# First version of a hand-synchronised raw kernel: four selective-scan layers over interleaved tile pairs, then a top-1 eight-expert FFN, each with a residual and a layernorm

A Trainium2 kernel in raw Bass, reviewed for correctness before it was run.

## The reference

~~~python
import numpy as np
import jax
import jax.numpy as jnp
def _softmax(x, axis=-1):
    return jax.nn.softmax(x, axis=axis)
def _gelu(x):
    return jax.nn.gelu(x, approximate=True)
def _silu(x):
    return jax.nn.silu(x)
def _sigmoid(x):
    return jax.nn.sigmoid(x)
def _layernorm(x, axis=-1, eps=1e-05):
    m = jnp.mean(x, axis=axis, keepdims=True)
    v = jnp.var(x, axis=axis, keepdims=True)
    return (x - m) / jnp.sqrt(v + eps)
def _scatter_add(tgt, idx, src, axis=0):
    return tgt.at[idx].add(src)
def _segment_sum(src, seg, n):
    return jax.ops.segment_sum(src, seg, n)
kernel_name = 'mk_seq_postln_d1_jaxref_r8_36794d'
def setup_inputs(seed: int=0):
    np.random.seed(seed)
    _w = jnp.asarray
    def _L0_attn_setup():
        import jax, jax.numpy as jnp
        import numpy as np
        N_LAYERS = 4
        D_MODEL = 128
        D_INNER = 256
        D_STATE = 16
        D_CONV = 4
        DT_RANK = 64
        BATCH = 2
        SEQLEN = 64
        def _silu(v):
            return v * jax.nn.sigmoid(v)
        def _causal_conv(u, w, b):
            up = jnp.pad(u, ((0, 0), (D_CONV - 1, 0), (0, 0)))
            k = w.T[:, None, :]
            out = jax.lax.conv_general_dilated(up, k, window_strides=(1,), padding='VALID', dimension_numbers=('NWC', 'WIO', 'NWC'), feature_group_count=D_INNER)
            return out + b
        def _mamba_layer(x, wi, cw, cb, wx, wdt, bdt, Alog, Dp, wo):
            xz = jnp.einsum('bld,ed->ble', x, wi)
            u, z = jnp.split(xz, 2, axis=-1)
            u = _silu(_causal_conv(u, cw, cb))
            x_dbl = jnp.einsum('bld,ed->ble', u, wx)
            dt = x_dbl[..., :DT_RANK]
            Bm = x_dbl[..., DT_RANK:DT_RANK + D_STATE]
            Cm = x_dbl[..., DT_RANK + D_STATE:]
            delta = jax.nn.softplus(jnp.einsum('blr,dr->bld', dt, wdt) + bdt)
            A = -jnp.exp(Alog)
            dA = jnp.exp(jnp.einsum('bld,dn->bldn', delta, A))
            dBu = jnp.einsum('bld,bln->bldn', delta * u, Bm)
            def step(h, inp):
                dA_t, dBu_t, C_t = inp
                h = dA_t * h + dBu_t
                y = jnp.einsum('bdn,bn->bd', h, C_t)
                return (h, y)
            h0 = jnp.zeros((x.shape[0], D_INNER, D_STATE), x.dtype)
            _, ys = jax.lax.scan(step, h0, (dA.transpose(1, 0, 2, 3), dBu.transpose(1, 0, 2, 3), Cm.transpose(1, 0, 2)))
            y = ys.transpose(1, 0, 2) + u * Dp
            y = y * _silu(z)
            return jnp.einsum('bld,ed->ble', y, wo)
        key = jax.random.key(seed)
        ks = jax.random.split(key, 8)
        s = 0.02
        x = jax.random.normal(ks[0], (BATCH, SEQLEN, D_MODEL), jnp.float32)
        in_proj_w = jax.random.normal(ks[1], (N_LAYERS, 2 * D_INNER, D_MODEL), jnp.float32) * s
        conv_w = jax.random.normal(ks[2], (N_LAYERS, D_INNER, D_CONV), jnp.float32) * 0.1
        conv_b = jnp.zeros((N_LAYERS, D_INNER), jnp.float32)
        x_proj_w = jax.random.normal(ks[3], (N_LAYERS, DT_RANK + 2 * D_STATE, D_INNER), jnp.float32) * s
        dt_proj_w = jax.random.normal(ks[4], (N_LAYERS, D_INNER, DT_RANK), jnp.float32) * DT_RANK ** (-0.5)
        dt = jnp.exp(jax.random.uniform(ks[5], (N_LAYERS, D_INNER), jnp.float32) * (np.log(0.1) - np.log(0.001)) + np.log(0.001))
        dt_proj_b = jnp.log(jnp.expm1(dt))
        A_log = jnp.log(jnp.broadcast_to(jnp.arange(1, D_STATE + 1, dtype=jnp.float32), (N_LAYERS, D_INNER, D_STATE)))
        D = jnp.ones((N_LAYERS, D_INNER), jnp.float32)
        out_proj_w = jax.random.normal(ks[6], (N_LAYERS, D_MODEL, D_INNER), jnp.float32) * s
        return dict(x=x, in_proj_w=in_proj_w, conv_w=conv_w, conv_b=conv_b, x_proj_w=x_proj_w, dt_proj_w=dt_proj_w, dt_proj_b=dt_proj_b, A_log=A_log, D=D, out_proj_w=out_proj_w)
    _L0_attn_in = _L0_attn_setup()
    def _L0_ffn_setup():
        import jax, jax.numpy as jnp
        import numpy as np
        B, S, H, FFN, E = (2, 256, 128, 512, 8)
        key = jax.random.key(seed)
        k0, k1, k2, k3 = jax.random.split(key, 4)
        return {'hidden_states': jax.random.normal(k0, (B, S, H), dtype=jnp.float32), 'Wr': jax.random.normal(k1, (H, E), dtype=jnp.float32) * 0.02, 'br': jnp.zeros((E,), dtype=jnp.float32), 'W1': jax.random.normal(k2, (E, H, FFN), dtype=jnp.float32) * 0.02, 'W2': jax.random.normal(k3, (E, FFN, H), dtype=jnp.float32) * 0.02}
    _L0_ffn_in = _L0_ffn_setup()
    _d = {'L0_attn_x': _L0_attn_in['x'], 'L0_attn_in_proj_w': _L0_attn_in['in_proj_w'], 'L0_attn_conv_w': _L0_attn_in['conv_w'], 'L0_attn_conv_b': _L0_attn_in['conv_b'], 'L0_attn_x_proj_w': _L0_attn_in['x_proj_w'], 'L0_attn_dt_proj_w': _L0_attn_in['dt_proj_w'], 'L0_attn_dt_proj_b': _L0_attn_in['dt_proj_b'], 'L0_attn_A_log': _L0_attn_in['A_log'], 'L0_attn_D': _L0_attn_in['D'], 'L0_attn_out_proj_w': _L0_attn_in['out_proj_w'], 'L0_ffn_Wr': _L0_ffn_in['Wr'], 'L0_ffn_br': _L0_ffn_in['br'], 'L0_ffn_W1': _L0_ffn_in['W1'], 'L0_ffn_W2': _L0_ffn_in['W2']}
    _x0 = _d['L0_attn_x']
    _d['L0_attn_x'] = jax.random.normal(jax.random.fold_in(jax.random.key(seed), 1), (32, 256, 128), dtype=_x0.dtype)
    del _x0
    return _d
def reference(L0_attn_x, L0_attn_in_proj_w, L0_attn_conv_w, L0_attn_conv_b, L0_attn_x_proj_w, L0_attn_dt_proj_w, L0_attn_dt_proj_b, L0_attn_A_log, L0_attn_D, L0_attn_out_proj_w, L0_ffn_Wr, L0_ffn_br, L0_ffn_W1, L0_ffn_W2):
    def _L0_attn_ref(x, in_proj_w, conv_w, conv_b, x_proj_w, dt_proj_w, dt_proj_b, A_log, D, out_proj_w):
        import jax, jax.numpy as jnp
        import numpy as np
        N_LAYERS = 4
        D_MODEL = 128
        D_INNER = 256
        D_STATE = 16
        D_CONV = 4
        DT_RANK = 64
        BATCH = 2
        SEQLEN = 64
        def _silu(v):
            return v * jax.nn.sigmoid(v)
        def _causal_conv(u, w, b):
            up = jnp.pad(u, ((0, 0), (D_CONV - 1, 0), (0, 0)))
            k = w.T[:, None, :]
            out = jax.lax.conv_general_dilated(up, k, window_strides=(1,), padding='VALID', dimension_numbers=('NWC', 'WIO', 'NWC'), feature_group_count=D_INNER)
            return out + b
        def _mamba_layer(x, wi, cw, cb, wx, wdt, bdt, Alog, Dp, wo):
            xz = jnp.einsum('bld,ed->ble', x, wi)
            u, z = jnp.split(xz, 2, axis=-1)
            u = _silu(_causal_conv(u, cw, cb))
            x_dbl = jnp.einsum('bld,ed->ble', u, wx)
            dt = x_dbl[..., :DT_RANK]
            Bm = x_dbl[..., DT_RANK:DT_RANK + D_STATE]
            Cm = x_dbl[..., DT_RANK + D_STATE:]
            delta = jax.nn.softplus(jnp.einsum('blr,dr->bld', dt, wdt) + bdt)
            A = -jnp.exp(Alog)
            dA = jnp.exp(jnp.einsum('bld,dn->bldn', delta, A))
            dBu = jnp.einsum('bld,bln->bldn', delta * u, Bm)
            def step(h, inp):
                dA_t, dBu_t, C_t = inp
                h = dA_t * h + dBu_t
                y = jnp.einsum('bdn,bn->bd', h, C_t)
                return (h, y)
            h0 = jnp.zeros((x.shape[0], D_INNER, D_STATE), x.dtype)
            _, ys = jax.lax.scan(step, h0, (dA.transpose(1, 0, 2, 3), dBu.transpose(1, 0, 2, 3), Cm.transpose(1, 0, 2)))
            y = ys.transpose(1, 0, 2) + u * Dp
            y = y * _silu(z)
            return jnp.einsum('bld,ed->ble', y, wo)
        for i in range(N_LAYERS):
            x = _mamba_layer(x, in_proj_w[i], conv_w[i], conv_b[i], x_proj_w[i], dt_proj_w[i], dt_proj_b[i], A_log[i], D[i], out_proj_w[i])
        return x
    def _L0_ffn_ref(hidden_states, Wr, br, W1, W2):
        import jax, jax.numpy as jnp
        import numpy as np
        B, S, H, FFN, E = (2, 256, 128, 512, 8)
        b, s, h = hidden_states.shape
        x = hidden_states.reshape(-1, h)
        route = jax.nn.sigmoid(x @ Wr + br)
        max_prob = jnp.max(route, axis=1, keepdims=True)
        max_ind = jnp.argmax(route, axis=1)
        out = jnp.zeros_like(x)
        n_experts = Wr.shape[1]
        for e in range(n_experts):
            mask = (max_ind == e)[:, None].astype(x.dtype)
            y = jax.nn.gelu(x @ W1[e], approximate=False) @ W2[e]
            out = out + mask * y
        out = out * max_prob
        return out.reshape(b, s, h)
    x = L0_attn_x
    x = _layernorm(x + _L0_attn_ref(x, L0_attn_in_proj_w, L0_attn_conv_w, L0_attn_conv_b, L0_attn_x_proj_w, L0_attn_dt_proj_w, L0_attn_dt_proj_b, L0_attn_A_log, L0_attn_D, L0_attn_out_proj_w), axis=-1)
    x = _layernorm(x + _L0_ffn_ref(x, L0_ffn_Wr, L0_ffn_br, L0_ffn_W1, L0_ffn_W2), axis=-1)
    return x
_drawn_inputs = setup_inputs
def setup_inputs(seed=0):
    import zlib
    import numpy as np
    out = dict(_drawn_inputs(seed))
    spreads = {'L0_attn_conv_b': (0.0, 0.1), 'L0_attn_D': (1.0, 0.2), 'L0_ffn_br': (0.0, 0.273)}
    factors = {}
    for name, (base, spread) in spreads.items():
        noise = np.random.default_rng([zlib.crc32(name.encode()), seed]).standard_normal(out[name].shape)
        drawn = base * np.exp(spread * noise) if base else spread * noise
        out[name] = jnp.asarray(drawn.astype(out[name].dtype))
    for name, factor in factors.items():
        out[name] = (out[name] * factor).astype(out[name].dtype)
    return out
~~~

## The kernel

A first version; none has passed the check yet.

The kernel runs the whole post-norm layer on one core. Sixteen 512-token tiles pass in interleaved pairs through four selective-scan layers, so that projection, convolution and softplus of step s+1 overlap the sixteen state scans of step s. B and C rows are split into three bf16 parts and broadcast over partitions by selector matmuls; the decay stays in PSUM with zeroed sequence-start columns, and the state sum accumulates on TensorE through an identity. A second phase normalises the residual, routes each token to one expert, runs all experts under a mask, and normalises and stores the result.

~~~python
from contextlib import ExitStack
import numpy as np
import concourse.bass as bass
from concourse import mybir
ALU = mybir.AluOpType
ACT = mybir.ActivationFunctionType
F32 = mybir.dt.float32
BF16 = mybir.dt.bfloat16
AX_X = mybir.AxisListType.X
P = 128
LAYERS, D_MODEL, D_INNER, D_STATE, D_CONV, DT_RANK = 4, 128, 256, 16, 4, 64
SEQ = 256
T = 512
SPT = T // SEQ
BLK = T // P
HALVES = D_INNER // P
EXPERTS, FFN = 8, 512
FCH = FFN // P
EPS = 1e-5
STEPS_PER_PAIR = 2 * LAYERS
BC = 2 * D_STATE
PARTS = 3
SIGMOID_ONE = float(25 * np.log(2.0))
def layer_stack_moe(nc, x, w_in, w_bc, w_dt, w_delta, w_out, chan, a_log, sel, ident, w_r, b_r, w1, w2, out):
    tiles = x.shape[0] * x.shape[1] // T
    steps = tiles * LAYERS
    x_t = x.rearrange("s (b p) d -> (s b) p d", p=P).rearrange("(t b) p d -> t p b d", b=BLK)
    out_t = out.rearrange("s (b p) d -> (s b) p d", p=P).rearrange("(t b) p d -> t p b d", b=BLK)
    with ExitStack() as ctx:
        def sb(name, shape, dt=F32):
            return ctx.enter_context(nc.sbuf_tensor(name, shape, dt))
        def bank(name):
            return ctx.enter_context(nc.psum_tensor(name, [P, 512], F32))
        def sem(name):
            return ctx.enter_context(nc.semaphore(name))
        w_in_sb = sb("w_in_sb", [P, LAYERS, 2 * D_INNER])
        w_bc_sb = sb("w_bc_sb", [P, LAYERS, HALVES, PARTS * BC])
        w_dt_sb = sb("w_dt_sb", [P, LAYERS, HALVES, DT_RANK])
        w_delta_sb = sb("w_delta_sb", [DT_RANK, LAYERS, D_INNER])
        w_out_sb = sb("w_out_sb", [P, LAYERS, HALVES, D_MODEL])
        chan_sb = sb("chan_sb", [P, LAYERS, HALVES, D_CONV + 3])
        a_sb = sb("a_sb", [P, LAYERS * HALVES * D_STATE])
        a_exp = sb("a_exp", [P, LAYERS * HALVES * D_STATE])
        sel_sb = sb("sel_sb", [PARTS * BC, BC, P], BF16)
        ident_sb = sb("ident_sb", [P, P])
        w_r_sb = sb("w_r_sb", [P, EXPERTS])
        b_r_sb = sb("b_r_sb", [P, EXPERTS])
        w1_sb = sb("w1_sb", [P, EXPERTS, FFN])
        w2_sb = sb("w2_sb", [P, EXPERTS, FCH, D_MODEL])
        residual = sb("residual", [P, tiles * BLK, D_MODEL])
        x_stage = sb("x_stage", [P, 2, BLK, D_MODEL])
        layer_in = sb("layer_in", [P, 2, T])
        conv = sb("conv", [P, HALVES, T])
        u = sb("u", [P, 2, HALVES, T])
        z_gate = sb("z_gate", [P, 2, HALVES, T])
        bc_rest = sb("bc_rest", [PARTS * BC, T])
        bc_mid = sb("bc_mid", [PARTS * BC, T], BF16)
        bc_parts = sb("bc_parts", [PARTS * BC, 2, T], BF16)
        dt_rows = sb("dt_rows", [DT_RANK, T])
        sp_exp = sb("sp_exp", [P, HALVES, T])
        sp_relu = sb("sp_relu", [P, HALVES, T])
        delta = sb("delta", [P, 2, HALVES, T])
        du = sb("du", [P, 2, HALVES, T])
        dbu = sb("dbu", [P, 2, HALVES * T])
        h_state = sb("h_state", [P, 2, HALVES * T])
        c_bcast = sb("c_bcast", [P, 2, T])
        ch = sb("ch", [P, 2, HALVES, T])
        y_skip = sb("y_skip", [P, HALVES, T])
        gated = sb("gated", [P, HALVES, T])
        warm = sb("warm", [P, 1])
        ps_b, ps_c, ps_da0, ps_da1, ps_y0, ps_y1, ps_j0, ps_j1 = [bank(f"ps{i}") for i in range(8)]
        ps_da, ps_y = [ps_da0, ps_da1], [ps_y0, ps_y1]
        x1 = u
        x1_t = layer_in
        hid = sb("hid", [P, 2, FCH, T])
        moe = conv
        ln_stats = sb("ln_stats", [P, 2, BLK, 6])
        ln_mv = sb("ln_mv", [P, 2, BLK, 2])
        ln_rstd = sb("ln_rstd", [P, 2, BLK])
        var_eps = sb("var_eps", [P, 2, BLK])
        minus_half = sb("minus_half", [P, BLK])
        lg = sb("lg", [P, BLK, EXPERTS])
        lg_max = sb("lg_max", [P, BLK])
        rank = sb("rank", [P, BLK, EXPERTS])
        prio = sb("prio", [P, BLK, EXPERTS])
        mask = sb("mask", [P, 2, BLK, EXPERTS])
        prob_t = sb("prob_t", [P, BLK])
        prob = sb("prob", [P, 2, BLK])
        names = ["w_loaded", "moe_loaded", "x_loaded", "zeroed", "a_neg", "a_ready",
                 "in_mm", "out_mm", "u_mm", "z_mm", "bc_mm", "dt_mm", "delta_mm",
                 "b_ready", "c_ready", "y_mm",
                 "in_ready", "conv_init", "conv_tap", "conv_done",
                 "u_ready", "z_ready", "bc_hi", "bc_rest_s", "bc_mid_s", "bc_midrow", "bc_lo", "dt_ready",
                 "sp_abs", "sp_e", "sp_ln", "delta_ready", "du_ready",
                 "da_ready", "c_copied", "dbu_ready", "scanned", "ch_ready",
                 "y_taken", "gate_ready", "res_init", "res_done",
                 "st", "mv", "rs", "x1_ready", "xt_mm", "xt_ready", "lg_mm", "rt", "pr", "route_ready", "prob_ready", "var_s",
                 "hid_mm", "hid_ready", "ffn_mm", "ffn_taken", "moe_done", "fin", "st2", "mv2", "rs2", "o_ready", "stored"]
        S = {n: sem(n) for n in names}
        (w_loaded, moe_loaded, x_loaded, zeroed, a_neg, a_ready,
         in_mm, out_mm, u_mm, z_mm, bc_mm, dt_mm, delta_mm,
         b_ready, c_ready, y_mm,
         in_ready, conv_init, conv_tap, conv_done,
         u_ready, z_ready, bc_hi, bc_rest_s, bc_mid_s, bc_midrow, bc_lo, dt_ready,
         sp_abs, sp_e, sp_ln, delta_ready, du_ready,
         da_ready, c_copied, dbu_ready, scanned, ch_ready,
         y_taken, gate_ready, res_init, res_done,
         st, mv, rs, x1_ready, xt_mm, xt_ready, lg_mm, rt, pr, route_ready, prob_ready, var_s,
         hid_mm, hid_ready, ffn_mm, ffn_taken, moe_done, fin, st2, mv2, rs2, o_ready, stored) = [S[n] for n in names]
        WEIGHT_DMAS, MOE_DMAS = 10, 3
        def wait(eng, s, count):
            if isinstance(count, int) and count <= 0:
                return
            eng.wait_ge(s, count)
        def run_steps(eng, step):
            for s in range(2):
                step(s, s)
            loops = (steps - STEPS_PER_PAIR) // STEPS_PER_PAIR
            with eng.Fori(0, loops) as j:
                for k in range(2, 2 + STEPS_PER_PAIR):
                    step(j * STEPS_PER_PAIR + k, k % STEPS_PER_PAIR)
            for s in range(steps - 6, steps):
                step(s, s % STEPS_PER_PAIR)
        def tile_of(s, k):
            if isinstance(s, int):
                return (s // STEPS_PER_PAIR) * 2 + k % 2
            return (s - k) // (STEPS_PER_PAIR // 2) + k % 2
        block = ctx.enter_context(nc.Block())
        @block.sync
        def _(sp):
            for dst, src in ((ident_sb[:, :], ident), (w_in_sb[:, :, :], w_in), (chan_sb[:, :, :, :], chan),
                             (w_bc_sb[:, :, :, :], w_bc), (w_dt_sb[:, :, :, :], w_dt),
                             (w_delta_sb[:, :, :], w_delta), (a_sb[:, :], a_log), (sel_sb[:, :, :], sel),
                             (w_out_sb[:, :, :, :], w_out), (w_r_sb[:, :], w_r)):
                sp.dma_start(dst, src).then_inc(w_loaded, 16)
            for t in range(2):
                sp.dma_start(x_stage[:, t], x_t[t]).then_inc(x_loaded, 16)
            sp.dma_start(w1_sb[:, :, :], w1).then_inc(moe_loaded, 16)
            sp.dma_start(w2_sb[:, :, :, :], w2).then_inc(moe_loaded, 16)
            sp.dma_start(b_r_sb[:, :], b_r.rearrange("(a e) -> a e", a=1).to_broadcast([P, EXPERTS])).then_inc(moe_loaded, 16)
            with sp.Fori(1, tiles // 2) as j:
                for half in range(2):
                    sp.wait_ge(in_mm, (j - 1) * STEPS_PER_PAIR + half + 1)
                    sp.wait_ge(res_init, (j - 1) * 2 + half + 1)
                    sp.wait_ge(w_loaded, 16 * WEIGHT_DMAS)
                    sp.dma_start(x_stage[:, half], x_t[bass.ds(j * 2 + half, 1)].rearrange("t p b d -> (t p) b d")
                                 ).then_inc(x_loaded, 16)
            with sp.Fori(0, tiles // 2) as j:
                for half in range(2):
                    sp.wait_ge(o_ready, j * 2 + half + 1)
                    sp.wait_ge(w_loaded, 16 * WEIGHT_DMAS)
                    sp.dma_start(out_t[bass.ds(j * 2 + half, 1)].rearrange("t p b d -> (t p) b d"),
                                 z_gate[:, half, 0, :].rearrange("p (b d) -> p b d", b=BLK)).then_inc(stored, 16)
            sp.wait_ge(stored, 16 * tiles)
        @block.tensor
        def _(pe):
            def project_in(p, k):
                wait(pe, sp_abs, 4 * p)
                if k < 2:
                    pe.wait_ge(x_loaded, 16 * (tile_of(p, k) + 1))
                    for b in range(BLK):
                        last = pe.transpose(ps_j0[:, b * P:(b + 1) * P], x_stage[:, k % 2, b, :], ident_sb[:, :])
                    last.then_inc(in_mm, 1)
                else:
                    pe.wait_ge(gate_ready, p - 1)
                    for h in range(HALVES):
                        last = pe.matmul(ps_j0[:, :], w_out_sb[:, k // 2 - 1, h, :], gated[:, h, :],
                                         start=(h == 0), stop=(h == HALVES - 1))
                    last.then_inc(in_mm, 1)
            def project_out(s):
                pe.wait_ge(gate_ready, s + 1)
                wait(pe, sp_abs, 4 * (s + 1) + 2)
                for b in range(BLK):
                    for h in range(HALVES):
                        last = pe.matmul(ps_j1[:, b * P:(b + 1) * P], gated[:, h, b * P:(b + 1) * P],
                                         w_out_sb[:, LAYERS - 1, h, :], start=(h == 0), stop=(h == HALVES - 1))
                last.then_inc(out_mm, 1)
            def half_in(p, k, dst, which, done):
                pe.matmul(dst[:, :], w_in_sb[:, k // 2, which * P:(which + 1) * P], layer_in[:, k % 2, :],
                          start=True, stop=True).then_inc(done, 1)
            def project_u(p, k):
                pe.wait_ge(in_ready, p + 1)
                wait(pe, sp_abs, 4 * p - 2)
                half_in(p, k, ps_j1, 0, u_mm)
                half_in(p, k, ps_j0, 1, u_mm)
            def project_z(p, k):
                pe.wait_ge(conv_done, 2 * p + 1)
                half_in(p, k, ps_j1, 2, z_mm)
                pe.wait_ge(conv_done, 2 * p + 2)
                half_in(p, k, ps_j0, 3, z_mm)
            def project_bc_dt(p, k):
                pe.wait_ge(u_ready, p + 1)
                pe.wait_ge(z_ready, 2 * p + 1)
                for h in range(HALVES):
                    last = pe.matmul(ps_j1[0:PARTS * BC, :], w_bc_sb[:, k // 2, h, :], u[:, k % 2, h, :],
                                     start=(h == 0), stop=(h == HALVES - 1))
                last.then_inc(bc_mm, 1)
                pe.wait_ge(z_ready, 2 * p + 2)
                for h in range(HALVES):
                    last = pe.matmul(ps_j0[0:DT_RANK, :], w_dt_sb[:, k // 2, h, :], u[:, k % 2, h, :],
                                     start=(h == 0), stop=(h == HALVES - 1))
                last.then_inc(dt_mm, 1)
            def project_delta(p, k):
                pe.wait_ge(dt_ready, p + 1)
                pe.wait_ge(bc_rest_s, p + 1)
                pe.matmul(ps_j1[:, :], w_delta_sb[:, k // 2, 0:P], dt_rows[:, :], start=True, stop=True).then_inc(delta_mm, 1)
                pe.matmul(ps_j0[:, :], w_delta_sb[:, k // 2, P:2 * P], dt_rows[:, :], start=True, stop=True).then_inc(delta_mm, 1)
            def broadcast(s, k, n):
                q = s * D_STATE + n
                if n == 0:
                    pe.wait_ge(bc_midrow, s + 1)
                    pe.wait_ge(bc_lo, s + 1)
                wait(pe, dbu_ready, q)
                pe.matmul(ps_b[:, :], sel_sb[:, n, :], bc_parts[:, k % 2, :], start=True, stop=True).then_inc(b_ready, 1)
                wait(pe, c_copied, q)
                pe.matmul(ps_c[:, :], sel_sb[:, D_STATE + n, :], bc_parts[:, k % 2, :], start=True, stop=True).then_inc(c_ready, 1)
            def sum_states(s, n):
                q = s * D_STATE + n
                pe.wait_ge(ch_ready, q + 1)
                if n == 0:
                    wait(pe, y_taken, s)
                for h in range(HALVES):
                    last = pe.matmul(ps_y[h][:, :], ident_sb[:, :], ch[:, q % 2 if isinstance(q, int) else n % 2, h, :],
                                     start=(n == 0), stop=(n == D_STATE - 1))
                last.then_inc(y_mm, 1)
            def step(s, k):
                k1 = (k + 1) % STEPS_PER_PAIR
                last_step = isinstance(s, int) and s == steps - 1
                for n in range(D_STATE):
                    broadcast(s, k, n)
                    if n == 4 and (k - 1) % STEPS_PER_PAIR >= STEPS_PER_PAIR - 2 and not (isinstance(s, int) and s == 0):
                        project_out(s - 1)
                    if not last_step:
                        if n == 4:
                            project_in(s + 1, k1)
                        if n == 5:
                            if (k - 1) % STEPS_PER_PAIR >= STEPS_PER_PAIR - 2 and not (isinstance(s, int) and s == 0):
                                pe.wait_ge(res_done, tile_of(s - 1, (k - 1) % STEPS_PER_PAIR) + 1)
                            project_u(s + 1, k1)
                        if n == 8:
                            project_z(s + 1, k1)
                        if n == 9:
                            project_bc_dt(s + 1, k1)
                        if n == 11:
                            project_delta(s + 1, k1)
                    if n >= 2:
                        sum_states(s, n - 2)
                sum_states(s, D_STATE - 2)
                sum_states(s, D_STATE - 1)
            pe.wait_ge(w_loaded, 16 * WEIGHT_DMAS)
            project_in(0, 0)
            project_u(0, 0)
            project_z(0, 0)
            project_bc_dt(0, 0)
            project_delta(0, 0)
            run_steps(pe, step)
            project_out(steps - 1)
            pe.wait_ge(moe_loaded, 16 * MOE_DMAS)
            pe.wait_ge(res_done, tiles)
            def prepare(t, half):
                pe.wait_ge(x1_ready, t + 1)
                wait(pe, xt_ready, t)
                for b in range(BLK):
                    last = pe.transpose(ps_b[:, b * P:(b + 1) * P], x1[:, half, 0, b * P:(b + 1) * P], ident_sb[:, :])
                last.then_inc(xt_mm, 1)
                pe.wait_ge(xt_ready, t + 1)
                wait(pe, route_ready, t)
                for b in range(BLK):
                    last = pe.matmul(ps_c[:, b * EXPERTS:(b + 1) * EXPERTS], x1_t[:, half, b * P:(b + 1) * P], w_r_sb[:, :],
                                     start=True, stop=True)
                last.then_inc(lg_mm, 1)
            hid_banks = [ps_da0, ps_da1, ps_y0, ps_y1]
            ffn_banks = [ps_j0, ps_j1]
            def up(t, half, e):
                c = t * EXPERTS + e
                for f in range(FCH):
                    wait(pe, hid_ready, (c - 1) * FCH + f + 1)
                    pe.matmul(hid_banks[f][:, :], w1_sb[:, e, f * P:(f + 1) * P], x1_t[:, half, :],
                              start=True, stop=True).then_inc(hid_mm, 1)
            def down(t, e):
                c = t * EXPERTS + e
                pe.wait_ge(hid_ready, (c + 1) * FCH)
                wait(pe, ffn_taken, c - 1)
                for b in range(BLK):
                    for f in range(FCH):
                        last = pe.matmul(ffn_banks[e % 2][:, b * P:(b + 1) * P], hid[:, e % 2, f, b * P:(b + 1) * P],
                                         w2_sb[:, e, f, :], start=(f == 0), stop=(f == FCH - 1))
                last.then_inc(ffn_mm, 1)
            def tile(t, half, ahead):
                up(t, half, 0)
                for e in range(EXPERTS):
                    if e + 1 < EXPERTS:
                        up(t, half, e + 1)
                    if e == 4 and ahead:
                        prepare(t + 1, 1 - half)
                    down(t, e)
            prepare(0, 0)
            tile(0, 0, True)
            tile(1, 1, True)
            with pe.Fori(1, tiles // 2 - 1) as j:
                tile(j * 2, 0, True)
                tile(j * 2 + 1, 1, True)
            tile(tiles - 2, 0, True)
            tile(tiles - 1, 1, False)
        @block.scalar
        def _(act):
            CONV_B, DELTA_B, SKIP = D_CONV, D_CONV + 1, D_CONV + 2
            def chan_of(k, h, c):
                return chan_sb[:, k // 2, h, c:c + 1]
            def take_in(p, k):
                act.wait_ge(in_mm, p + 1)
                act.copy(layer_in[:, k % 2, :], ps_j0[:, :]).then_inc(in_ready, 1)
                if k < 2:
                    act.copy(residual[:, bass.ds(tile_of(p, k) * BLK, BLK), :], x_stage[:, k % 2]
                             ).then_inc(res_init, 1)
            def start_conv(p, k):
                for h, bk in ((0, ps_j1), (1, ps_j0)):
                    act.wait_ge(u_mm, 2 * p + h + 1)
                    act.activation(conv[:, h, :], bk[:, :], ACT.Identity, bias=chan_of(k, h, CONV_B),
                                   scale=chan_of(k, h, D_CONV - 1)).then_inc(conv_init, 1)
            def silus(p, k):
                act.wait_ge(conv_done, 2 * p + 2)
                wait(act, y_taken, p - 1)
                act.activation(u[:, k % 2], conv[:, :, :], ACT.Silu).then_inc(u_ready, 1)
                wait(act, gate_ready, p - 1)
                for h, bk in ((0, ps_j1), (1, ps_j0)):
                    act.wait_ge(z_mm, 2 * p + h + 1)
                    act.activation(z_gate[:, k % 2, h, :], bk[:, :], ACT.Silu).then_inc(z_ready, 1)
            def split_high(p, k):
                act.wait_ge(bc_mm, p + 1)
                act.copy(bc_parts[:, k % 2, :], ps_j1[0:PARTS * BC, :]).then_inc(bc_hi, 1)
                act.wait_ge(dt_mm, p + 1)
                act.copy(dt_rows[:, :], ps_j0[0:DT_RANK, :]).then_inc(dt_ready, 1)
            def split_mid(p, k):
                act.wait_ge(bc_rest_s, p + 1)
                act.copy(bc_mid[:, :], bc_rest[:, :]).then_inc(bc_mid_s, 1)
                act.wait_ge(bc_mid_s, p + 1)
                act.copy(bc_parts[BC:2 * BC, k % 2, :], bc_mid[BC:2 * BC, :]).then_inc(bc_midrow, 1)
            def softplus(p, k):
                wait(act, delta_ready, p)
                for h, bk in ((0, ps_j1), (1, ps_j0)):
                    act.wait_ge(delta_mm, 2 * p + h + 1)
                    act.activation(sp_exp[:, h, :], bk[:, :], ACT.Abs, bias=chan_of(k, h, DELTA_B)).then_inc(sp_abs, 1)
                    act.activation(sp_relu[:, h, :], bk[:, :], ACT.Relu, bias=chan_of(k, h, DELTA_B)).then_inc(sp_abs, 1)
                act.activation(warm[:, :], ident_sb[:, 0:1], ACT.Ln, bias=1.0)
                act.wait_ge(sp_abs, 4 * (p + 1))
                act.activation(sp_exp[:, :, :], sp_exp[:, :, :], ACT.Exp, scale=-1.0).then_inc(sp_e, 1)
                act.wait_ge(sp_e, p + 1)
                act.activation(sp_exp[:, :, :], sp_exp[:, :, :], ACT.Ln, bias=1.0).then_inc(sp_ln, 1)
            def decay(s, k, n):
                q = s * D_STATE + n
                if n == 0:
                    act.wait_ge(delta_ready, s + 1)
                for h in range(HALVES):
                    wait(act, scanned, 2 * q - 1 + h)
                    col = (k // 2 * HALVES + h) * D_STATE + n
                    act.activation(ps_da[h][:, :].rearrange("p (s t) -> p s t", s=SPT)[:, :, 1:SEQ],
                                   delta[:, k % 2, h, :].rearrange("p (s t) -> p s t", s=SPT)[:, :, 1:SEQ],
                                   ACT.Exp, scale=a_sb[:, col:col + 1]).then_inc(da_ready, 1)
                wait(act, ch_ready, q - 1)
                act.wait_ge(c_ready, q + 1)
                act.copy(c_bcast[:, n % 2, :], ps_c[:, :]).then_inc(c_copied, 1)
            def step(s, k):
                k1 = (k + 1) % STEPS_PER_PAIR
                last_step = isinstance(s, int) and s == steps - 1
                for n in range(D_STATE):
                    decay(s, k, n)
                    if not last_step:
                        if n == 4:
                            take_in(s + 1, k1)
                        if n == 5:
                            start_conv(s + 1, k1)
                        if n == 8:
                            silus(s + 1, k1)
                        if n == 9:
                            split_high(s + 1, k1)
                        if n == 10:
                            split_mid(s + 1, k1)
                        if n == 11:
                            softplus(s + 1, k1)
            act.wait_ge(w_loaded, 16 * WEIGHT_DMAS)
            act.activation(a_exp[:, :], a_sb[:, :], ACT.Exp).then_inc(a_neg, 1)
            act.wait_ge(a_neg, 1)
            act.mul(a_sb[:, :], a_exp[:, :], -1.0).then_inc(a_ready, 1)
            take_in(0, 0)
            start_conv(0, 0)
            silus(0, 0)
            split_high(0, 0)
            split_mid(0, 0)
            softplus(0, 0)
            act.wait_ge(a_ready, 1)
            act.wait_ge(zeroed, 2)
            run_steps(act, step)
            hid_banks = [ps_da0, ps_da1, ps_y0, ps_y1]
            def prepare(t, half):
                act.wait_ge(xt_mm, t + 1)
                act.copy(x1_t[:, half, :], ps_b[:, :]).then_inc(xt_ready, 1)
                act.wait_ge(rt, 6 * t + 3)
                act.activation(prob_t[:, :], lg_max[:, :], ACT.Tanh, scale=0.5).then_inc(pr, 1)
            def gelu(t, e):
                c = t * EXPERTS + e
                wait(act, ffn_mm, c - 1)
                for f in range(FCH):
                    act.wait_ge(hid_mm, c * FCH + f + 1)
                    act.activation(hid[:, e % 2, f, :], hid_banks[f][:, :], ACT.Gelu).then_inc(hid_ready, 1)
            def tile(t, half, ahead):
                gelu(t, 0)
                for e in range(EXPERTS):
                    if e + 1 < EXPERTS:
                        gelu(t, e + 1)
                    if e == 4 and ahead:
                        prepare(t + 1, 1 - half)
            prepare(0, 0)
            tile(0, 0, True)
            tile(1, 1, True)
            with act.Fori(1, tiles // 2 - 1) as j:
                tile(j * 2, 0, True)
                tile(j * 2 + 1, 1, True)
            tile(tiles - 2, 0, True)
            tile(tiles - 1, 1, False)
        @block.vector
        def _(dve):
            SKIP = D_CONV + 2
            def conv_taps(p, k, shift, h):
                bk = (ps_j1, ps_j0)[h]
                src = bk[:, :].rearrange("p (s t) -> p s t", s=SPT)[:, :, 0:SEQ - shift]
                acc = conv[:, h, :].rearrange("p (s t) -> p s t", s=SPT)[:, :, shift:SEQ]
                if shift == 1:
                    dve.wait_ge(conv_init, 2 * p + h + 1)
                else:
                    dve.wait_ge(conv_tap, 4 * p + 2 * (shift - 2) + h + 1)
                tap = dve.scalar_tensor_tensor(acc, src, chan_sb[:, k // 2, h, D_CONV - 1 - shift:D_CONV - shift], acc,
                                               ALU.mult, ALU.add)
                if shift < D_CONV - 1:
                    tap.then_inc(conv_tap, 1)
                else:
                    tap.then_inc(conv_done, 1)
            def split_rest(p, k):
                dve.wait_ge(bc_hi, p + 1)
                wait(dve, bc_mid_s, p)
                dve.tensor_tensor(bc_rest[:, :], ps_j1[0:PARTS * BC, :], bc_parts[:, k % 2, :], ALU.subtract
                                  ).then_inc(bc_rest_s, 1)
            def split_low(p, k):
                dve.wait_ge(bc_mid_s, p + 1)
                dve.tensor_tensor(bc_parts[2 * BC:3 * BC, k % 2, :], bc_rest[2 * BC:3 * BC, :], bc_mid[2 * BC:3 * BC, :],
                                  ALU.subtract).then_inc(bc_lo, 1)
            def take_y(s, k):
                dve.wait_ge(y_mm, (s + 1) * D_STATE)
                wait(dve, gate_ready, s)
                for h in range(HALVES):
                    last = dve.scalar_tensor_tensor(y_skip[:, h, :], u[:, k % 2, h, :], chan_sb[:, k // 2, h, SKIP:SKIP + 1],
                                                    ps_y[h][:, :], ALU.mult, ALU.add)
                last.then_inc(y_taken, 1)
            def add_residual(s, k):
                t = tile_of(s, k)
                dve.wait_ge(out_mm, t + 1)
                dve.wait_ge(res_init, t + 1)
                rows = residual[:, bass.ds(t * BLK, BLK), :]
                dve.tensor_tensor(rows, ps_j1[:, :].rearrange("p (b d) -> p b d", b=BLK), rows, ALU.add).then_inc(res_done, 1)
            def inputs(s, k, n):
                q = s * D_STATE + n
                if n == 0:
                    dve.wait_ge(du_ready, s + 1)
                dve.wait_ge(b_ready, q + 1)
                wait(dve, scanned, 2 * (q - 1))
                dve.tensor_tensor(dbu[:, n % 2, :].rearrange("p (h t) -> p h t", h=HALVES), du[:, k % 2],
                                  ps_b[:, :].unsqueeze(1).to_broadcast([P, HALVES, T]), ALU.mult).then_inc(dbu_ready, 1)
            def scan(s, n):
                q = s * D_STATE + n
                dve.wait_ge(dbu_ready, q + 1)
                wait(dve, ch_ready, q - 1)
                for h in range(HALVES):
                    dve.wait_ge(da_ready, 2 * q + h + 1)
                    dve.tensor_tensor_scan(h_state[:, n % 2, h * T:(h + 1) * T], ps_da[h][:, :],
                                           dbu[:, n % 2, h * T:(h + 1) * T], 0.0, ALU.mult, ALU.add).then_inc(scanned, 1)
            def step(s, k):
                k1 = (k + 1) % STEPS_PER_PAIR
                km = (k - 1) % STEPS_PER_PAIR
                first_step = isinstance(s, int) and s == 0
                last_step = isinstance(s, int) and s == steps - 1
                inputs(s, k, 0)
                for n in range(D_STATE):
                    if n + 1 < D_STATE:
                        inputs(s, k, n + 1)
                    scan(s, n)
                    if n == 1 and not first_step:
                        take_y(s - 1, km)
                    if n == 4 and km >= STEPS_PER_PAIR - 2 and not first_step:
                        add_residual(s - 1, km)
                    if not last_step:
                        if n in (5, 6, 7):
                            for h in range(HALVES):
                                conv_taps(s + 1, k1, n - 4, h)
                        if n == 9:
                            split_rest(s + 1, k1)
                        if n == 11:
                            split_low(s + 1, k1)
            dve.memset(ps_da0[:, :], 0.0).then_inc(zeroed, 1)
            dve.memset(ps_da1[:, :], 0.0).then_inc(zeroed, 1)
            dve.wait_ge(w_loaded, 16 * WEIGHT_DMAS)
            for shift in (1, 2, 3):
                for h in range(HALVES):
                    conv_taps(0, 0, shift, h)
            split_rest(0, 0)
            split_low(0, 0)
            run_steps(dve, step)
            take_y(steps - 1, STEPS_PER_PAIR - 1)
            add_residual(steps - 1, STEPS_PER_PAIR - 1)
            ffn_banks = [ps_j0, ps_j1]
            def blocks(ap):
                return ap.rearrange("p (b d) -> p b d", b=BLK)
            def norm_in(t, half):
                for b in range(BLK):
                    last = dve.bn_stats(ln_stats[:, 0, b, :], residual[:, bass.ds(t * BLK + b, 1), :].rearrange("p a d -> p (a d)"))
                last.then_inc(st, 1)
                dve.wait_ge(zeroed, 3)
                dve.wait_ge(st, t + 1)
                for b in range(BLK):
                    last = dve.bn_aggr(ln_mv[:, 0, b, :], ln_stats[:, 0, b, :])
                last.then_inc(mv, 1)
                dve.wait_ge(rs, t + 1)
                for b in range(BLK):
                    last = dve.tensor_scalar(x1[:, half, 0, b * P:(b + 1) * P],
                                             residual[:, bass.ds(t * BLK + b, 1), :].rearrange("p a d -> p (a d)"),
                                             ln_mv[:, 0, b, 0:1], ln_rstd[:, 0, b:b + 1], ALU.subtract, ALU.mult)
                last.then_inc(x1_ready, 1)
            def route(t, half):
                dve.wait_ge(lg_mm, t + 1)
                dve.tensor_tensor(lg[:, :, :], ps_c[:, 0:BLK * EXPERTS].rearrange("p (b e) -> p b e", b=BLK),
                                  b_r_sb[:, :].unsqueeze(1).to_broadcast([P, BLK, EXPERTS]), ALU.add).then_inc(rt, 1)
                dve.wait_ge(rt, 6 * t + 1)
                dve.tensor_scalar(lg[:, :, :], lg[:, :, :], SIGMOID_ONE, None, ALU.min).then_inc(rt, 1)
                dve.wait_ge(rt, 6 * t + 2)
                wait(dve, pr, t)
                dve.tensor_reduce(lg_max[:, :], lg[:, :, :], AX_X, ALU.max).then_inc(rt, 1)
                dve.wait_ge(rt, 6 * t + 3)
                dve.tensor_tensor(rank[:, :, :], lg[:, :, :], lg_max[:, :].unsqueeze(2).to_broadcast([P, BLK, EXPERTS]),
                                  ALU.is_equal).then_inc(rt, 1)
                dve.wait_ge(rt, 6 * t + 4)
                dve.tensor_tensor(rank[:, :, :], rank[:, :, :], prio[:, :, :], ALU.mult).then_inc(rt, 1)
                dve.wait_ge(rt, 6 * t + 5)
                dve.tensor_reduce(prob[:, half, :], rank[:, :, :], AX_X, ALU.max).then_inc(rt, 1)
                dve.wait_ge(rt, 6 * t + 6)
                dve.tensor_tensor(mask[:, half], rank[:, :, :], prob[:, half, :].unsqueeze(2).to_broadcast([P, BLK, EXPERTS]),
                                  ALU.is_equal).then_inc(route_ready, 1)
                dve.wait_ge(route_ready, t + 1)
                dve.wait_ge(pr, t + 1)
                dve.tensor_scalar(prob[:, half, :], prob_t[:, :], 0.5, 0.5, ALU.mult, ALU.add).then_inc(prob_ready, 1)
            def combine(t, half, e):
                c = t * EXPERTS + e
                dve.wait_ge(ffn_mm, c + 1)
                wait(dve, ffn_taken, c)
                for b in range(BLK):
                    cols = slice(b * P, (b + 1) * P)
                    m = mask[:, half, b, e:e + 1]
                    if e == 0:
                        last = dve.tensor_scalar(moe[:, 0, cols], ffn_banks[e % 2][:, cols], m, None, ALU.mult)
                    else:
                        last = dve.scalar_tensor_tensor(moe[:, 0, cols], ffn_banks[e % 2][:, cols], m, moe[:, 0, cols],
                                                        ALU.mult, ALU.add)
                last.then_inc(ffn_taken, 1)
            def finish(t, half):
                dve.wait_ge(ffn_taken, (t + 1) * EXPERTS)
                dve.wait_ge(prob_ready, t + 1)
                for b in range(BLK):
                    cols = slice(b * P, (b + 1) * P)
                    last = dve.scalar_tensor_tensor(moe[:, 1, cols], moe[:, 0, cols], prob[:, half, b:b + 1],
                                                    x1[:, half, 0, cols], ALU.mult, ALU.add)
                last.then_inc(fin, 1)
                dve.wait_ge(fin, t + 1)
                for b in range(BLK):
                    last = dve.bn_stats(ln_stats[:, 1, b, :], moe[:, 1, b * P:(b + 1) * P])
                last.then_inc(st2, 1)
                dve.wait_ge(zeroed, 3)
                dve.wait_ge(st2, t + 1)
                for b in range(BLK):
                    last = dve.bn_aggr(ln_mv[:, 1, b, :], ln_stats[:, 1, b, :])
                last.then_inc(mv2, 1)
                dve.wait_ge(rs2, t + 1)
                wait(dve, stored, 16 * (t - 1))
                for b in range(BLK):
                    cols = slice(b * P, (b + 1) * P)
                    last = dve.tensor_scalar(z_gate[:, half, 0, cols], moe[:, 1, cols], ln_mv[:, 1, b, 0:1],
                                             ln_rstd[:, 1, b:b + 1], ALU.subtract, ALU.mult)
                last.then_inc(o_ready, 1)
            def tile(t, half, ahead):
                for e in range(EXPERTS):
                    if e == 2 and ahead:
                        norm_in(t + 1, 1 - half)
                    combine(t, half, e)
                    if e == 5 and ahead:
                        route(t + 1, 1 - half)
                finish(t, half)
            dve.wait_ge(moe_loaded, 16 * MOE_DMAS)
            dve.wait_ge(res_done, tiles)
            for e in range(EXPERTS):
                last = dve.memset(prio[:, :, e:e + 1], float(EXPERTS - e))
            last.then_inc(zeroed, 1)
            dve.wait_ge(zeroed, 3)
            norm_in(0, 0)
            route(0, 0)
            tile(0, 0, True)
            tile(1, 1, True)
            with dve.Fori(1, tiles // 2 - 1) as j:
                tile(j * 2, 0, True)
                tile(j * 2 + 1, 1, True)
            tile(tiles - 2, 0, True)
            tile(tiles - 1, 1, False)
        @block.gpsimd
        def _(pool):
            def make_delta(p, k):
                pool.wait_ge(sp_ln, p + 1)
                pool.tensor_tensor(delta[:, k % 2], sp_relu[:, :, :], sp_exp[:, :, :], ALU.add).then_inc(delta_ready, 1)
            def make_du(p, k):
                pool.wait_ge(delta_ready, p + 1)
                pool.wait_ge(u_ready, p + 1)
                pool.tensor_tensor(du[:, k % 2], delta[:, k % 2], u[:, k % 2], ALU.mult).then_inc(du_ready, 1)
            def gate(s, k):
                pool.wait_ge(y_taken, s + 1)
                pool.wait_ge(z_ready, 2 * (s + 1))
                if (k - 1) % STEPS_PER_PAIR < STEPS_PER_PAIR - 2:
                    wait(pool, in_mm, s + 2 if not (isinstance(s, int) and s == 0) else 0)
                else:
                    wait(pool, out_mm, tile_of(s - 1, (k - 1) % STEPS_PER_PAIR) + 1 if not (isinstance(s, int) and s == 0) else 0)
                pool.tensor_tensor(gated[:, :, :], y_skip[:, :, :], z_gate[:, k % 2], ALU.mult).then_inc(gate_ready, 1)
            def weigh(s, n):
                q = s * D_STATE + n
                pool.wait_ge(scanned, 2 * (q + 1))
                pool.wait_ge(c_copied, q + 1)
                wait(pool, y_mm, q - 1)
                pool.tensor_tensor(ch[:, n % 2], h_state[:, n % 2, :].rearrange("p (h t) -> p h t", h=HALVES),
                                   c_bcast[:, n % 2, :].unsqueeze(1).to_broadcast([P, HALVES, T]), ALU.mult
                                   ).then_inc(ch_ready, 1)
            def step(s, k):
                k1 = (k + 1) % STEPS_PER_PAIR
                for n in range(D_STATE):
                    weigh(s, n)
                    if n == 2 and not (isinstance(s, int) and s == 0):
                        gate(s - 1, (k - 1) % STEPS_PER_PAIR)
                    if not (isinstance(s, int) and s == steps - 1):
                        if n == 12:
                            make_delta(s + 1, k1)
                        if n == 13:
                            make_du(s + 1, k1)
            make_delta(0, 0)
            make_du(0, 0)
            run_steps(pool, step)
            gate(steps - 1, STEPS_PER_PAIR - 1)
            def rstd(which, t, have, done, nth):
                pool.wait_ge(var_s, 1)
                pool.wait_ge(have, t + 1)
                pool.tensor_scalar(var_eps[:, which, :], ln_mv[:, which, :, 1], EPS, None, ALU.add).then_inc(var_s, 1)
                pool.wait_ge(var_s, nth)
                pool.tensor_tensor(ln_rstd[:, which, :], var_eps[:, which, :], minus_half[:, :], ALU.pow).then_inc(done, 1)
            pool.memset(minus_half[:, :], -0.5).then_inc(var_s, 1)
            rstd(0, 0, mv, rs, 2)
            with pool.Fori(0, tiles - 1) as t:
                rstd(0, t + 1, mv, rs, 2 * t + 3)
                rstd(1, t, mv2, rs2, 2 * t + 4)
            rstd(1, tiles - 1, mv2, rs2, 2 * tiles + 1)
def build(nc, args):
    layer_stack_moe(nc, *args)
def kernel(**inputs):
    import concourse.bacc as _bacc
    from concourse import mybir as _mybir
    from concourse.bass_utils import run_bass_kernel_spmd as _run
    a = {k.replace("L0_attn_", "").replace("L0_ffn_", ""): np.asarray(v) for k, v in inputs.items()}
    def by_channel(v):
        return v.reshape(LAYERS, HALVES, P, -1).transpose(2, 0, 1, 3)
    xp = a["x_proj_w"].transpose(0, 2, 1).reshape(LAYERS, HALVES, P, -1).transpose(2, 0, 1, 3)
    arrays = {
        "x": a["x"],
        "w_in": a["in_proj_w"].transpose(2, 0, 1),
        "w_bc": np.concatenate([xp[..., DT_RANK:]] * PARTS, axis=-1),
        "w_dt": xp[..., :DT_RANK],
        "w_delta": a["dt_proj_w"].transpose(2, 0, 1),
        "w_out": a["out_proj_w"].transpose(0, 2, 1).reshape(LAYERS, HALVES, P, D_MODEL).transpose(2, 0, 1, 3),
        "chan": np.concatenate([by_channel(a["conv_w"]), by_channel(a["conv_b"]), by_channel(a["dt_proj_b"]),
                                by_channel(a["D"])], axis=-1),
        "a_log": by_channel(a["A_log"]).reshape(P, -1),
        "sel": np.tile(np.eye(BC, dtype=np.float32), (PARTS, 1))[:, :, None].repeat(P, 2).astype(_mybir.dt.np(BF16)),
        "ident": np.eye(P, dtype=np.float32),
        "w_r": a["Wr"],
        "b_r": a["br"],
        "w1": a["W1"].transpose(1, 0, 2),
        "w2": a["W2"].reshape(EXPERTS, FCH, P, D_MODEL).transpose(2, 0, 1, 3),
    }
    nc = _bacc.Bacc("TRN2", target_bir_lowering=False, num_devices=1)
    feed, args = {}, []
    for name, v in arrays.items():
        v = np.ascontiguousarray(v)
        feed[f"in_{name}"] = v
        args.append(nc.dram_tensor(f"in_{name}", v.shape, _mybir.dt.from_np(v.dtype), kind="ExternalInput").ap())
    args.append(nc.dram_tensor("out", a["x"].shape, F32, kind="ExternalOutput").ap())
    build(nc, args)
    r = _run(nc, [feed], core_ids=[0])
    return r.results[0]["out"]
~~~

## The check

The check is the build for the chip, then a run in the instruction-level simulator with its race detector on. The run must end, and the outputs must be finite and agree with the reference within bounds. The ways it can end:

A. it passes
B. a data race: two accesses to the same memory (SBUF, PSUM or DRAM) that nothing orders, a PSUM bank conflict among them
C. a semaphore race: a wait that different increments can meet, or an increment or clear that is not ordered with a wait and can change what the wait sees
D. deadlock or hang: instructions wait on each other for ever, whether the build finds the cycle, the simulator stops, or the run times out
E. NaN or inf turns up in an output or on the way
F. wrong values: finite, but they differ from the reference by more than the check allows
G. a read of memory that was never written or still holds another tile's data, or an access out of bounds
H. the build refuses the kernel: no space, an operand or instruction that the hardware rules do not allow, or a check of the builder such as low-precision accumulation
I. the chip stops the program with an error

## The review, before the run

**Geometry.** `tiles` is 16 and `steps` is 64. `run_steps` covers 0–1, then 2–57 in seven trips, then 58–63. `tile_of` gives the same tile for an integer step and a loop expression. SBUF sums to about 211.8 KB per partition against about 212,800 usable bytes, which is tight but fits. There are 65 semaphores and all eight PSUM banks are in use.

**Scan loop, found safe.**
- `ps_da`: `decay` waits `scanned` at `2 * q - 1 + h`, exactly the previous scan of that half. Columns 0 and 256 stay zero from the memsets, and ACT waits `zeroed` at 2.
- `ps_b` and `ps_c`: PE waits `dbu_ready` and `c_copied` at q; the readers wait q+1.
- `dbu`, `h_state`, `c_bcast`, `ch`: each two-slot reuse waits for the reader of q-2.
- `ps_y`: PE waits `y_taken` at s when n is 0, and `take_y` waits for all 16 sums. Both groups have their own bank.
- `gated`: `gate(s)` waits `in_mm` at s+2, or `out_mm` after a last layer. This matches the PE reader of step s-1.
- `u`, `z_gate`, `delta`, `du`: reuse two steps later is covered by `y_taken`, `gate_ready` or the scan chain.

**Shared banks `ps_j0` and `ps_j1`.** The order per step is input, u, z, bc/dt, delta. Each overwrite waits for its reader: `in_ready`, `conv_done`, `z_ready`, `dt_ready`, `bc_rest_s`. `project_in` waits `sp_abs` at 4p, which is all of softplus p-1. `project_u` waits 4p-2, which is its `ps_j1` half. `project_u` also waits `res_done` after a `project_out`.

**The place that deserves least trust: `project_out`.** It waits `wait(pe, sp_abs, 4 * (s + 1) + 2)`. Inside the pipeline it runs during step s+1. Softplus s+1 has already been issued by then and was the last reader of `ps_j1`, so the threshold is right there. For example, `project_out(62)` in step 63 needs 254, and softplus 63 brings the count to 256.

The drain call `project_out(steps - 1)` uses the same formula with s = 63, so it needs 4·64+2 = 258. `sp_abs` is raised only in `softplus`, four times a call. The calls are the prologue plus one `softplus(s + 1)` in each of steps 0 to 62, because `if not last_step` skips step 63. That is 64 calls and 256 increments. There is no softplus 64, so 258 is never reached.

PE then stops before its final `out_mm` increment. DVE stops in `add_residual(steps - 1, ...)`, which waits `out_mm` at 16. ACT, Pool and the store loop on SP wait for phase-two signals that never come. The data do not matter, and no other line raises `sp_abs`.

**What could stop it earlier.** `x_loaded` counts two DMAs in flight at the start, and PE waits for 16. The Trainium skill's DMA page warns that such a count can be filled by parts of both transfers. This is a real weakness on the chip. A detector that treats transfers from one queue as unordered would report it first. The weight loads are waited for only at their full total.

Same-engine read-after-write pairs (`sp_exp`, `bc_mid`, the conv taps, `delta` to `du`) all have a wait. `warm` is rewritten only by ACT, and ACT's wait on `sp_e` stands between two rewrites. Each VectorE instruction has at most one PSUM tensor input, and Pool touches no PSUM. `pow` on Pool and the dynamic slices are the remaining build risks.

**Values.** Tap indices, softplus as relu plus log1p, the hi/mid/low split, skip term and erf Gelu match the reference. No uninitialised read was found in phase one. Phase two was followed only as far as showing that it cannot begin.

Chances: A 1%, B 4%, C 7%, D 78%, E 1%, F 1%, G 2%, H 5%, I 1%.

Forecast: D

## The result

The version failed with a semaphore race.

~~~text
SemaphoreRace: PE (I-140) waits for semaphore $102 x_loaded >= 16, which can be met by SP (I-62) (incremented it to 16) and also by SP (I-63) (incremented it to 32): on hardware the wait may pass after either.
~~~

## The repair

A later version passed the same check. Against the failing version:

~~~diff
--- before.py
+++ after.py
@@ -79,6 +79,8 @@
         ln_rstd = sb("ln_rstd", [P, 2, BLK])
         var_eps = sb("var_eps", [P, 2, BLK])
         minus_half = sb("minus_half", [P, BLK])
+        eps = sb("eps", [P, BLK])
+        scratch = sb("scratch", [P, 1])
         lg = sb("lg", [P, BLK, EXPERTS])
         lg_max = sb("lg_max", [P, BLK])
         rank = sb("rank", [P, BLK, EXPERTS])
@@ -86,7 +88,7 @@
         mask = sb("mask", [P, 2, BLK, EXPERTS])
         prob_t = sb("prob_t", [P, BLK])
         prob = sb("prob", [P, 2, BLK])
-        names = ["w_loaded", "moe_loaded", "x_loaded", "zeroed", "a_neg", "a_ready",
+        names = ["w_loaded", "moe_loaded", "x_loaded0", "x_loaded1", "zeroed", "a_neg", "a_ready",
                  "in_mm", "out_mm", "u_mm", "z_mm", "bc_mm", "dt_mm", "delta_mm",
                  "b_ready", "c_ready", "y_mm",
                  "in_ready", "conv_init", "conv_tap", "conv_done",
@@ -95,9 +97,9 @@
                  "da_ready", "c_copied", "dbu_ready", "scanned", "ch_ready",
                  "y_taken", "gate_ready", "res_init", "res_done",
                  "st", "mv", "rs", "x1_ready", "xt_mm", "xt_ready", "lg_mm", "rt", "pr", "route_ready", "prob_ready", "var_s",
-                 "hid_mm", "hid_ready", "ffn_mm", "ffn_taken", "moe_done", "fin", "st2", "mv2", "rs2", "o_ready", "stored"]
+                 "hid_mm", "hid_ready", "ffn_mm", "ffn_taken", "moe_done", "fin", "st2", "mv2", "rs2", "o_ready", "stored0", "stored1"]
         S = {n: sem(n) for n in names}
-        (w_loaded, moe_loaded, x_loaded, zeroed, a_neg, a_ready,
+        (w_loaded, moe_loaded, x_loaded0, x_loaded1, zeroed, a_neg, a_ready,
          in_mm, out_mm, u_mm, z_mm, bc_mm, dt_mm, delta_mm,
          b_ready, c_ready, y_mm,
          in_ready, conv_init, conv_tap, conv_done,
@@ -106,7 +108,8 @@
          da_ready, c_copied, dbu_ready, scanned, ch_ready,
          y_taken, gate_ready, res_init, res_done,
          st, mv, rs, x1_ready, xt_mm, xt_ready, lg_mm, rt, pr, route_ready, prob_ready, var_s,
-         hid_mm, hid_ready, ffn_mm, ffn_taken, moe_done, fin, st2, mv2, rs2, o_ready, stored) = [S[n] for n in names]
+         hid_mm, hid_ready, ffn_mm, ffn_taken, moe_done, fin, st2, mv2, rs2, o_ready, stored0, stored1) = [S[n] for n in names]
+        x_loaded, stored = [x_loaded0, x_loaded1], [stored0, stored1]
         WEIGHT_DMAS, MOE_DMAS = 10, 3
         def wait(eng, s, count):
             if isinstance(count, int) and count <= 0:
@@ -125,6 +128,8 @@
             if isinstance(s, int):
                 return (s // STEPS_PER_PAIR) * 2 + k % 2
             return (s - k) // (STEPS_PER_PAIR // 2) + k % 2
+        def pair_of(s, k):
+            return s // STEPS_PER_PAIR if isinstance(s, int) else (s - k) // STEPS_PER_PAIR
         block = ctx.enter_context(nc.Block())
         @block.sync
         def _(sp):
@@ -134,30 +139,32 @@
                              (w_out_sb[:, :, :, :], w_out), (w_r_sb[:, :], w_r)):
                 sp.dma_start(dst, src).then_inc(w_loaded, 16)
             for t in range(2):
-                sp.dma_start(x_stage[:, t], x_t[t]).then_inc(x_loaded, 16)
+                sp.dma_start(x_stage[:, t], x_t[t]).then_inc(x_loaded[t], 16)
             sp.dma_start(w1_sb[:, :, :], w1).then_inc(moe_loaded, 16)
             sp.dma_start(w2_sb[:, :, :, :], w2).then_inc(moe_loaded, 16)
             sp.dma_start(b_r_sb[:, :], b_r.rearrange("(a e) -> a e", a=1).to_broadcast([P, EXPERTS])).then_inc(moe_loaded, 16)
             with sp.Fori(1, tiles // 2) as j:
                 for half in range(2):
-                    sp.wait_ge(in_mm, (j - 1) * STEPS_PER_PAIR + half + 1)
-                    sp.wait_ge(res_init, (j - 1) * 2 + half + 1)
+                    copied = sp.snap(j * 2 + (half - 1))
                     sp.wait_ge(w_loaded, 16 * WEIGHT_DMAS)
+                    sp.wait_ge(res_init, copied)
                     sp.dma_start(x_stage[:, half], x_t[bass.ds(j * 2 + half, 1)].rearrange("t p b d -> (t p) b d")
-                                 ).then_inc(x_loaded, 16)
+                                 ).then_inc(x_loaded[half], 16)
             with sp.Fori(0, tiles // 2) as j:
                 for half in range(2):
-                    sp.wait_ge(o_ready, j * 2 + half + 1)
+                    made = sp.snap(j * 2 + (half + 1))
                     sp.wait_ge(w_loaded, 16 * WEIGHT_DMAS)
+                    sp.wait_ge(o_ready, made)
                     sp.dma_start(out_t[bass.ds(j * 2 + half, 1)].rearrange("t p b d -> (t p) b d"),
-                                 z_gate[:, half, 0, :].rearrange("p (b d) -> p b d", b=BLK)).then_inc(stored, 16)
-            sp.wait_ge(stored, 16 * tiles)
+                                 z_gate[:, half, 0, :].rearrange("p (b d) -> p b d", b=BLK)).then_inc(stored[half], 16)
+            for half in range(2):
+                sp.wait_ge(stored[half], 16 * (tiles // 2))
         @block.tensor
         def _(pe):
             def project_in(p, k):
                 wait(pe, sp_abs, 4 * p)
                 if k < 2:
-                    pe.wait_ge(x_loaded, 16 * (tile_of(p, k) + 1))
+                    pe.wait_ge(x_loaded[k % 2], pair_of(p, k) * 16 + 16)
                     for b in range(BLK):
                         last = pe.transpose(ps_j0[:, b * P:(b + 1) * P], x_stage[:, k % 2, b, :], ident_sb[:, :])
                     last.then_inc(in_mm, 1)
@@ -169,7 +176,7 @@
                     last.then_inc(in_mm, 1)
             def project_out(s):
                 pe.wait_ge(gate_ready, s + 1)
-                wait(pe, sp_abs, 4 * (s + 1) + 2)
+                pe.wait_ge(sp_abs, 4 * steps if isinstance(s, int) and s == steps - 1 else 4 * (s + 1) + 2)
                 for b in range(BLK):
                     for h in range(HALVES):
                         last = pe.matmul(ps_j1[:, b * P:(b + 1) * P], gated[:, h, b * P:(b + 1) * P],
@@ -513,8 +520,8 @@
                 for b in range(BLK):
                     last = dve.bn_stats(ln_stats[:, 0, b, :], residual[:, bass.ds(t * BLK + b, 1), :].rearrange("p a d -> p (a d)"))
                 last.then_inc(st, 1)
-                dve.wait_ge(zeroed, 3)
                 dve.wait_ge(st, t + 1)
+                dve.memset(scratch[:, :], 0.0)
                 for b in range(BLK):
                     last = dve.bn_aggr(ln_mv[:, 0, b, :], ln_stats[:, 0, b, :])
                 last.then_inc(mv, 1)
@@ -571,13 +578,13 @@
                 for b in range(BLK):
                     last = dve.bn_stats(ln_stats[:, 1, b, :], moe[:, 1, b * P:(b + 1) * P])
                 last.then_inc(st2, 1)
-                dve.wait_ge(zeroed, 3)
                 dve.wait_ge(st2, t + 1)
+                dve.memset(scratch[:, :], 0.0)
                 for b in range(BLK):
                     last = dve.bn_aggr(ln_mv[:, 1, b, :], ln_stats[:, 1, b, :])
                 last.then_inc(mv2, 1)
                 dve.wait_ge(rs2, t + 1)
-                wait(dve, stored, 16 * (t - 1))
+                wait(dve, stored[half], 8 * (t - half))
                 for b in range(BLK):
                     cols = slice(b * P, (b + 1) * P)
                     last = dve.tensor_scalar(z_gate[:, half, 0, cols], moe[:, 1, cols], ln_mv[:, 1, b, 0:1],
@@ -647,12 +654,13 @@
             run_steps(pool, step)
             gate(steps - 1, STEPS_PER_PAIR - 1)
             def rstd(which, t, have, done, nth):
-                pool.wait_ge(var_s, 1)
                 pool.wait_ge(have, t + 1)
-                pool.tensor_scalar(var_eps[:, which, :], ln_mv[:, which, :, 1], EPS, None, ALU.add).then_inc(var_s, 1)
+                pool.tensor_tensor(var_eps[:, which, :], ln_mv[:, which, :, 1], eps[:, :], ALU.add).then_inc(var_s, 1)
                 pool.wait_ge(var_s, nth)
                 pool.tensor_tensor(ln_rstd[:, which, :], var_eps[:, which, :], minus_half[:, :], ALU.pow).then_inc(done, 1)
-            pool.memset(minus_half[:, :], -0.5).then_inc(var_s, 1)
+            pool.memset(minus_half[:, :], -0.5)
+            pool.memset(eps[:, :], EPS).then_inc(var_s, 1)
+            pool.wait_ge(var_s, 1)
             rstd(0, 0, mv, rs, 2)
             with pool.Fori(0, tiles - 1) as t:
                 rstd(0, t + 1, mv, rs, 2 * t + 3)
~~~

## Which parts matter

Each of these was run through the same check:

- only the part of the repair at lines 82 to 89 (from `lg = sb("lg", [P, BLK, EXPERTS])`) of the failing version: was refused by the build ("ValueError: too many values to unpack (expected 65) /   line 697, in kernel: build(nc, args) /   line 664, in build: layer_stack_moe(nc, *args)")
- only the part of the repair at lines 98 to 109 (from `"hid_mm", "hid_ready", "ffn_mm", "ffn_taken", "moe_done", "fin", "st2"`) of the failing version: was refused by the build ("ValueError: not enough values to unpack (expected 67, got 66) /   line 696, in kernel: build(nc, args) /   line 663, in build: layer_stack_moe(nc, *args)")
- the repair without its part at lines 98 to 109 (from `"hid_mm", "hid_ready", "ffn_mm", "ffn_taken", "moe_done", "fin", "st2"`) of the failing version: was refused by the build ("ValueError: too many values to unpack (expected 65) /   line 702, in kernel: build(nc, args) /   line 669, in build: layer_stack_moe(nc, *args)")
- the repair without its part at lines 172 to 518 (from `wait(pe, sp_abs, 4 * (s + 1) + 2)`) of the failing version: deadlocked ("DeadlockException: Deadlock detected! / simulate(): machine quiescent with 50 timeline(s) still parked — deadlock: /   core 0 I-12168: parked on SemWait { wait: SyncWait { sync_type: semaphore, id: 108, ant_name: Some("out_mm"), wait_mode: sem_ge_imm, wait_value: Some(16), wait_reg: None }, receive_overhead_ns: 11 }")

## Why

**The fault.** Two loads in flight count on one semaphore, and a wait asks for only the first of them. SP issues both initial loads with no wait between them:

`for t in range(2): sp.dma_start(x_stage[:, t], x_t[t]).then_inc(x_loaded, 16)`

PE's prologue calls `project_in(0, 0)`. There `wait(pe, sp_abs, 4 * p)` has count 0 and is skipped. The next line is `pe.wait_ge(x_loaded, 16 * (tile_of(p, k) + 1))`, which is 16 for tile 0.

The message fits this count. Only tile 0 gives a wait for 16, so I-140 is that wait. The first two increments of `x_loaded` are the two initial loads, so I-62 and I-63 are tiles 0 and 1. Nothing orders their completions, so 16 does not say that tile 0 is the one that landed.

**Why 16 is not enough.** The Trainium skill, page "DMA: Bandwidth & Descriptors", says that a transfer raises its semaphore in parts, one per participating DMA engine. Completion is also not first-in-first-out per issuing engine. A sum of 16 can therefore mix parts of both loads.

The same holds for later tiles, by arithmetic (not run). Tile 2's load waits for `in_mm` 1, `res_init` 1 and the weights, none of which says that tile 1 has landed, so it can be in flight with tile 1's load while PE waits for 32.

**What removes it.** The repair splits `x_loaded` into one semaphore per half and waits `pair_of(p, k) * 16 + 16`. The next load on a half waits `res_init` at `j * 2 + (half - 1)`. ACT raises that count only after `in_mm` of the previous tile of that half, and `in_mm` comes after PE's own wait. So at most one load per semaphore is in flight, and the count is exact. This is a cure, not a silencing.

Dropping SP's wait on `in_mm` is harmless, because `take_in` waits `in_mm` before the copy that raises `res_init`.

**The twin.** `stored` had the same shape: `wait(dve, stored, 16 * (t - 1))` while the store of tile t-1 may still be in flight. The repair splits it as well, with `8 * (t - half)`, which is 16 per earlier store of that half. That this wait alone would have been reported is not run.

**What the part runs decide.** Three of them ended in unpack errors, because the name list and the tuple no longer matched. They say nothing of the race.

The fourth, the repair without lines 172 to 518, kept the `x_loaded` split. It met no race report and deadlocked late. So the project-out change at line 172 is not what removes the race; it cures a second fault that lies behind it.

**The second fault.** In code order, PE finishes `run_steps` and calls `project_out(steps - 1)`. That waits `sp_abs` at 4·64+2 = 258, and only then does it raise `out_mm` to 16. DVE, after its own `run_steps` and `take_y`, calls `add_residual(steps - 1, ...)`, which waits `out_mm` at 16. That wait is the one in the printed message.

DVE thus waits for PE, and PE waits for increments that do not exist: 64 softplus calls give 256. The repaired line asks for `4 * steps`, which is 256. The printed message does not show PE's own wait; that link rests on the count.

**Not settled.** No run isolates the `scratch` memsets before `bn_aggr`, the `eps` tile in place of `tensor_scalar`, the moved `var_s` wait, or `sp.snap` with its reordered waits. None of them touches how many loads count on `x_loaded`. Whether the check needed any of them is not shown.

## On a chip

Yes: PE could pass the wait with part of tile 0 still unlanded and transpose stale rows of `x_stage`, and that wait would raise no error. This version would not show it as wrong outputs, because by the count of `sp_abs` its drain wait for 258 is never met and it would hang before any store; with that second fault mended, the sharing could give wrong values with no error. This rests on the Trainium skill's page "DMA: Bandwidth & Descriptors", which reports stale partitions from just this sharing in one trn2 test program; this kernel was not run on a chip.

## The review in hindsight

The review named the cause but chose another letter. It wrote that "`x_loaded` counts two DMAs in flight at the start, and PE waits for 16", called it "a real weakness on the chip", and then gave C 7%.

The step that went wrong is "A detector that treats transfers from one queue as unordered would report it first." That was left as a condition. The page it cited also says that completion is not first-in-first-out per issuing engine, and the check runs with its race detector on. The order of the two faults fits the result: the `x_loaded` wait is PE's second live wait, in the prologue, while the `sp_abs` wait for 258 comes after all 64 steps.

The review stopped at the start-up pair. It did not follow the same sharing into the later loads, nor into `wait(dve, stored, 16 * (t - 1))` in phase two, which it says it hardly followed.

Its deadlock is real. The run without lines 172 to 518 parked on `out_mm` at 16, as it predicted for DVE, but that fault stands second.

## What to carry to other kernels

For each DMA semaphore, count how many transfers can be in flight when a wait tests it. Unless the wait asks for the total of every transfer that can have been issued on that semaphore by the time it passes, give each in-flight slot its own semaphore, and check that the next transfer on a slot cannot be issued before the wait for the previous one has passed. Check loads and stores alike. When two faults are found, ask which one the run meets first: here the one in the prologue was reported and the one in the drain was not. In a pipelined kernel, also recount each threshold for the drain call, where the next step's increments never come.
